# A change to a kernel

A Trainium2 kernel in raw Bass. Each change is traced through the code before it is run; then its result is given, and at the end why.

## The inputs

From the reference program:

~~~python
kernel_name = 'mk_gnn_resnorm_d4_gnn_r32_3bca52'
~~~

The reference program's inputs, by name, type and shape:

~~~text
x: float32 [3125, 128]
src: int32 [100000]
dst: int32 [100000]
edge_attr_16: float32 [100000, 16]
edge_attr_32: float32 [100000, 32]
edge_type_9: int32 [100000]
L0_gnn_Wl1: float32 [128, 128]
L0_gnn_bl1: float32 [128]
L0_gnn_Wr1: float32 [128, 128]
L0_gnn_Wl2: float32 [128, 128]
L0_gnn_bl2: float32 [128]
L0_gnn_Wr2: float32 [128, 128]
L1_gnn_W_msg: float32 [128, 128]
L1_gnn_b_msg: float32 [128]
L1_gnn_edge_embed: float32 [9, 128]
L1_gnn_W_ih: float32 [384, 128]
L1_gnn_W_hh: float32 [384, 128]
L1_gnn_b_ih: float32 [384]
L1_gnn_b_hh: float32 [384]
L2_gnn_vn_emb: float32 [1, 128]
L2_gnn_conv_edge_w: float32 [3, 16, 128]
L2_gnn_conv_edge_b: float32 [3, 128]
L2_gnn_conv_w1: float32 [3, 128, 256]
L2_gnn_conv_b1: float32 [3, 256]
L2_gnn_conv_w2: float32 [3, 256, 128]
L2_gnn_conv_b2: float32 [3, 128]
L2_gnn_bn_gamma: float32 [3, 128]
L2_gnn_bn_beta: float32 [3, 128]
L2_gnn_vn_w1: float32 [2, 128, 256]
L2_gnn_vn_b1: float32 [2, 256]
L2_gnn_vn_g1: float32 [2, 256]
L2_gnn_vn_be1: float32 [2, 256]
L2_gnn_vn_w2: float32 [2, 256, 128]
L2_gnn_vn_b2: float32 [2, 128]
L2_gnn_vn_g2: float32 [2, 128]
L2_gnn_vn_be2: float32 [2, 128]
L3_gnn_Wl0: float32 [128, 128]
L3_gnn_bl0: float32 [128]
L3_gnn_Wr0: float32 [128, 128]
L3_gnn_br0: float32 [128]
L3_gnn_We0: float32 [32, 128]
L3_gnn_att0: float32 [4, 32]
L3_gnn_b0: float32 [128]
L3_gnn_g0: float32 [128]
L3_gnn_be0: float32 [128]
L3_gnn_Wl1: float32 [128, 128]
L3_gnn_bl1: float32 [128]
L3_gnn_Wr1: float32 [128, 128]
L3_gnn_br1: float32 [128]
L3_gnn_We1: float32 [32, 128]
L3_gnn_att1: float32 [4, 32]
L3_gnn_b1: float32 [128]
L3_gnn_g1: float32 [128]
L3_gnn_be1: float32 [128]
L3_gnn_Wl2: float32 [128, 128]
L3_gnn_bl2: float32 [128]
L3_gnn_Wr2: float32 [128, 128]
L3_gnn_br2: float32 [128]
L3_gnn_We2: float32 [32, 128]
L3_gnn_att2: float32 [1, 128]
L3_gnn_b2: float32 [128]
L3_gnn_g2: float32 [128]
L3_gnn_be2: float32 [128]
~~~

## The kernel

This version passes the check below. Parts that the changes do not touch are left out, as marked.

~~~python
import concourse.bass as bass
from concourse import mybir
from contextlib import ExitStack
F32, I32 = mybir.dt.float32, mybir.dt.int32
ALU, ACT, AX = mybir.AluOpType, mybir.ActivationFunctionType, mybir.AxisListType
P = 128
D = 128
N, E = 3125, 100000
TILES = -(-N // P)
NP = TILES * P
CH = 4
GE = CH * P
GROUPS = -(-E // GE)
CHUNKS = GROUPS * CH
EP = GROUPS * GE
STEPS = GROUPS + TILES - 1
RING = 8
PEEL = 12
NSG = STEPS + 4
NSP = STEPS + 12
BF16, F16 = mybir.dt.bfloat16, mybir.dt.float16
TYPES = 9
CROWS = GROUPS // 2
BIG = 1e30
EPS = 1e-5
INV = (1.0 + EPS) ** -0.5
# ... lines 27 to 32 stand in the diff
BANKS = len(BLOCKS)
assert (STEPS - PEEL) % (2 * RING) == 0 and NSG % (2 * RING) == 0 and CHUNKS % CROWS == 0
VEC_COLS = ["L2_gnn_vn_emb", "L2_gnn_conv_b1", "L2_gnn_conv_b2", "L2_gnn_bn_gamma", "L2_gnn_bn_beta", "L2_gnn_vn_b1",
            "L2_gnn_vn_g1", "L2_gnn_vn_be1", "L2_gnn_vn_b2", "L2_gnn_vn_g2", "L2_gnn_vn_be2", "L1_gnn_b_ih", "L1_gnn_b_hh",
            "L3_gnn_g0", "L3_gnn_be0", "L3_gnn_g1", "L3_gnn_be1"]
VEC_ROWS = (["L0_gnn_bl1", "L0_gnn_bl2", "L3_gnn_g2", "L3_gnn_be2"]
            + [f"L3_gnn_{v}{l}" for l in range(3) for v in ("bl", "br", "att", "b")])
def stages():
    whole = lambda *names: [(*n, False) for n in names]
    pieces = lambda *names: [(*n, True) for n in names]
    def norm(name):
# ... lines 44 to 50 left out
    for l in (1, 2):
        yield from whole(("dve", f"sage {l} edges"))
# ... lines 53 to 57 left out
    yield from whole(("dve", "gru edges"))
# ... lines 59 to 64 left out
    for l in range(3):
        yield from pieces(("pe", f"gin {l} rows"), ("act", f"gin {l} rows out"))
        yield from whole(("dve", f"gin {l} edges"))
# ... lines 68 to 76 left out
    for l in range(3):
        yield from pieces(("pe", f"gat {l} transpose"), ("act", f"gat {l} transposed"), ("pe", f"gat {l} left"),
                          ("dve", f"gat {l} left out"), ("pe", f"gat {l} right"), ("dve", f"gat {l} right out"),
                          ("act", f"gat {l} right part 0"), ("dve", f"gat {l} right rest 1"),
                          ("act", f"gat {l} right part 1"), ("dve", f"gat {l} right rest 2"),
                          ("act", f"gat {l} right part 2"))
        yield from whole(("dve", f"gat {l} edges"))
        yield from norm(f"gat {l}")
    yield from pieces(("dve", "gat 2 affine"), ("act", "gat 2 relu"))
# ... lines 86 to 90 left out
def build(nc, a, out):
    ctx = ExitStack()
    with ctx:
# ... lines 94 to 113 left out
        ident = sb("ident", [P, P])
# ... lines 115 to 120 left out
        ends, endi, past_g = hr[:, 2000:2000 + GROUPS], hr[0:TILES - 1, 2200:2200 + GROUPS].bitcast(I32), \
            hr[:, 2400:2400 + GROUPS]
# ... lines 123 to 129 left out
        step_i = sb("step_i", [1, 3 * NSP], I32)
        tile_i, need_i, slot_i = (step_i[:, k * NSP:(k + 1) * NSP] for k in range(3))
        group_i = sb("group_i", [1, NSP], I32)
        idx_in = xr[:, 0:3 * CHUNKS].bitcast(I32).rearrange("p (k c) -> p k c", k=3)
        packed = w1[:, 0:GROUPS * 16]
# ... lines 135 to 139 left out
        taken_g = sb("taken_g", [1, GROUPS])
        taken_i = sb("taken_i", [1, GROUPS], I32)
# ... lines 142 to 146 left out
        Gall = arena[:, 0:RING * CH * D]
        G = [Gall[:, i * CH * D:(i + 1) * CH * D] for i in range(RING)]
# ... lines 149 to 164 left out
        OHTB = [spare[i // 2][:, i % 2 * 256:(i % 2 + 1) * 256].bitcast(BF16) for i in range(RING)]
        OHB = [spare[RING // 2 + i // 2][:, i % 2 * 256:(i % 2 + 1) * 256].bitcast(BF16) for i in range(RING)]
        msg, lk = spare[RING:RING + 2], spare[RING + 2:RING + 4]
# ... lines 168 to 170 left out
        score = [sb(f"score{i}", [P, 16]) for i in range(4)]
# ... lines 172 to 198 left out
        ps = ctx.enter_context(nc.psum_tensor("ps", [P, 4096], F32))
        def bank(i, n=512, p=P):
            return ps[0:p, 512 * i:512 * i + n]
# ... lines 202 to 205 left out
        pen_rows = nc.dram_tensor("penalty_rows", (GROUPS * 16, P), F32, kind="Internal").ap()
# ... lines 207 to 234 left out
        before = dict(rows=0, listed=0, gathered=[0] * RING)
        def sems(name, *kinds, rows=0):
            d = {k: sem(f"{name}_{k}") for k in ("onehot", "scattered", "added", *kinds)}
            d["gathered"], d["gathered before"] = gathered, list(before["gathered"])
            used = [-(-(GROUPS - q) // RING) for q in range(RING)]
            d["landed"], d["passes before"] = groups_landed, len(EDGES)
            before["gathered"] = [b + 16 * CH * k for b, k in zip(before["gathered"], used)]
            d["listed"], d["listed before"] = lists_made, before["listed"]
            before["listed"] += GROUPS // 2 + 1
            if rows:
                d["edge_data"], d["rows"], d["rows before"] = edge_rows_in, rows, before["rows"]
                before["rows"] += 16 * rows * NSG // RING
            EDGES.append(name)
            return d
# ... lines 249 to 255 stand in the diff
               for l in range(3)]
        ALL = [*GIN, *GAT]
        HEADS = [4, 4, 1]
        def begin(eng, name):
            if TURNS[name]:
                eng.wait_ge(turn, TURNS[name])
            if PIECES[name]:
                for p in range(len(COLS)):
                    eng.wait_ge(piece[p], PIECES[name])
        def by_piece(eng, name):
            assert (name, True) in [s[1:] for s in ORDER]
            eng.wait_ge(turn, TURNS[name])
            for p, (c, w) in enumerate(COLS):
                if PIECES[name]:
                    eng.wait_ge(piece[p], PIECES[name])
                yield p, slice(c, c + w), range(c // P, (c + w) // P)
        STORES = 16 * 4
        PASS_TABLES = (*[f"gin {l} edges" for l in range(3)],
                       *[f"gat {l} edges" for l in range(3)])
        IN_TABLE = {name: STORES + 16 * len(COLS) * (k + 1) for k, name in enumerate(PASS_TABLES)}
        block = ctx.enter_context(nc.Block())
        def held(eng, semaphore, value):
            if not (isinstance(value, int) and value < 1):
                eng.wait_ge(semaphore, value)
        def on(s):
            return not isinstance(s, int) or s >= 0
        def walk(eng, body, ahead=0, rounds=1, each_turn=None):
            for s in range(-ahead, PEEL):
                body(s, s % RING)
            span = rounds * RING
            with eng.Fori(0, (STEPS - PEEL) // span) as j:
                if each_turn:
                    each_turn()
                for k in range(PEEL, PEEL + span):
                    body(j * span + k, k % RING)
        def rows_landed(s, u, S):
            n = S["rows"]
            return (s - u) * (16 * n // RING) + (16 * n + S["rows before"])
        def columns_of(b):
            return slice(BLOCKS[b][0] * P, (BLOCKS[b][-1] + 1) * P)
        @block.sync
        def _(sp):
            sp.dma_start(src_g[:, 0:CHUNKS], a["src_cols"]).then_inc(lists_in, 16)
            sp.dma_start(endi[:, :], a["dst_ends"].to_broadcast([TILES - 1, GROUPS])).then_inc(lists_in, 16)
# ... lines 300 to 312 left out
            def store_turned(s, u):
                row = s * P if isinstance(s, int) else sp.snap(s * P)
                held(sp, onehots_copied, s + 1)
                sp.dma_start(onehots16[bass.ds(row, P), :], turned16[u % 2]).then_inc(onehots_stored[u % 2], 16)
            def edge_rows(S, l_at, depth, parts, then=None):
                sp.wait_ge(stored, IN_TABLE[l_at])
                def load(s, u):
                    g = sp.value_load(group_i[0:1, bass.ds(s, 1)], min_val=0, max_val=GROUPS - 1)
                    held(sp, S["projected"], s - depth + 1)
                    if "scanned" in S:
                        held(sp, S["scanned"], s - depth + 1)
# ... lines 324 to 342 left out
            begin(sp, "sage 1 edges")
# ... lines 344 to 356 left out
            for k, name in enumerate(SUMS):
                begin(sp, name)
                for t in range(TILES):
                    i = k * TILES + t
                    held(sp, summed_up, TILES + i - len(ADJ) + 1 if i >= len(ADJ) else 0)
                    sp.dma_start(ADJ[i % len(ADJ)], adjacency_t[t * P:(t + 1) * P, :]).then_inc(counts_in[i % len(ADJ)], 16)
            for l in range(3):
                store(f"gin {l} rows out", hr, table)
                def gin_parts(g, u, s, l=l):
                    sp.dma_start(ea1[u % 4][0:64, :], a["ea16"][bass.ds(g * 64, 64), :]).then_inc(GIN[l]["edge_data"][u], 16)
# ... lines 367 to 369 left out
                edge_rows(GIN[l], f"gin {l} edges", 4, gin_parts, turned_parts if l == 0 else None)
# ... lines 371 to 375 left out
            for l in range(3):
                store(f"gat {l} left out", hr, table)
                H = HEADS[l]
                begin(sp, f"gat {l} edges")
# ... lines 380 to 382 left out
                def gat_parts(g, u, s, l=l, H=H):
                    sp.dma_start(ea4[u][:, :], a["ea32"][bass.ds(g * P, P), :]).then_inc(GAT[l]["edge_data"][u], 16)
                    sp.dma_start(pn[u][0:CH * H, :],
                                 pen_rows[bass.ds(g * 16, CH * H), :]).then_inc(GAT[l]["edge_data"][u], 16)
                    sp.dma_start(OHTB[u], onehots16[bass.ds(s * P, P), :]).then_inc(GAT[l]["edge_data"][u], 16)
                edge_rows(GAT[l], f"gat {l} edges", 4, gat_parts)
# ... lines 389 to 396 left out
            sp.wait_ge(stored, IN_TABLE["gat 2 edges"] + 16 * len(COLS))
        @block.gpsimd
        def _(pool):
# ... lines 400 to 427 left out
            def order_fields(s):
                g = pool.value_load(group_i[0:1, bass.ds(s, 1)], min_val=0, max_val=GROUPS - 1)
                pool.tensor_copy(fields[:, bass.ds(s * 16, 16)], packed[:, bass.ds(g * 16, 16)]).then_inc(fcopy, 1)
# ... lines 431 to 436 left out
            for S, name in zip(ALL, EDGES):
                pool.wait_ge(stored, IN_TABLE[name])
                def list_rows(k, slot, S=S):
                    pool.tensor_copy(idx8[slot][:, :], src_g[:, bass.ds(k * 2 * CH, 2 * CH)]).then_inc(S["listed"], 1)
# ... lines 441 to 447 left out
                def announce(k, slot, part, S=S):
# ... lines 449 to 451 left out
                    pool.sem_inc(S["landed"], 1)
                def fetch_groups(k, slot, S=S, list_rows=list_rows, fetch_rows=fetch_rows, announce=announce):
                    given_back = S["weighted"] if "weighted" in S else S["projected"]
# ... lines 455 to 458 left out
                    if reused:
                        if slot % 4 == 0:
                            pool.reg_load(taken, taken_i[0:1, bass.ds(k * 2 - RING, RING)])
                        for part in range(2):
                            pool.reg_alu(done[part], taken[slot % 4 * 2 + part], 1, ALU.max)
                        pool.wait_ge(given_back, pool.snap(done[0], min_val=1, max_val=STEPS))
                        pool.sem_inc(pairs_begun, 1)
                    pool.wait_ge(S["listed"], k + (1 + S["listed before"]))
# ... lines 467 to 471 left out
                    if reused:
                        pool.wait_ge(given_back, pool.snap(done[1], min_val=1, max_val=STEPS))
                        pool.sem_inc(pairs_begun, 1)
                    fetch_rows(slot, range(CH, 2 * CH))
                pairs, fetch = GROUPS // 2, fetch_groups
# ... lines 477 to 483 left out
                pool.wait_ge(S["listed"], pairs + 1 + S["listed before"])
# ... lines 485 to 487 left out
        def _(act):
# ... lines 489 to 505 left out
            def order_fields(s):
                g = act.value_load(group_i[0:1, bass.ds(s, 1)], min_val=0, max_val=GROUPS - 1)
                act.copy(fields[:, bass.ds(s * 16, 16)], packed[:, bass.ds(g * 16, 16)]).then_inc(fcopy, 1)
# ... lines 509 to 514 left out
            for t in range(TILES):
                steps = STEPS
                if t < TILES - 1:
                    steps = act.value_load(steps_to_end[t:t + 1, 0:1], min_val=1, max_val=STEPS)
                held(act, counts_out[t % 2], FLUSH * (t // 2))
                for b in range(PARTS):
                    cs = columns_of(b) if b < BANKS else slice(NP, COUNTED)
                    counted = ps[:, cs] if b < BANKS else bank(BANKS, TYPES + 1)
# ... lines 523 to 529 left out
            begin(act, "sage 1 edges")
# ... lines 531 to 552 left out
            out_of_psum("gru transposed", ht, ACT.Identity, bias=vn[:, 0:1])
            for l in range(3):
                out_of_psum(f"gin {l} rows out", hr)
                S = GIN[l]
                begin(act, f"gin {l} edges")
                def rectify(s, u, S=S):
                    act.wait_ge(S["projected"], s + 1)
                    held(act, S["scattered"], s - RING + 1)
                    act.activation(rows[u], bank(2 + u % 2), ACT.Relu).then_inc(S["rectified"], 1)
                def copy_turned(s, u):
                    act.wait_ge(onehots_turned, s + 1)
                    held(act, onehots_stored[u % 2], (s - u % 2) * 8)
                    act.copy(turned16[u % 2], bank(4 + u % 2)).then_inc(onehots_copied, 1)
                def body(s, u, rectify=rectify, copies=l == 0):
                    rectify(s + 1, (u + 1) % RING)
                    if copies and on(s - 1):
                        copy_turned(s - 1, u - 1)
                rectify(0, 0)
                walk(act, body, rounds=13)
# ... lines 572 to 575 left out
                if l < 2:
                    stage(f"gin {l} virtual up out")
                    for k in range(2):
                        v = act.activation(vm[:, k:k + 1], ps[:, 512 * k:512 * k + 1], ACT.Relu,
                                           scale=vs1[:, 2 * l + k:2 * l + k + 1], bias=vb1[:, 2 * l + k:2 * l + k + 1])
                    v.then_inc(turn, 1)
                    stage(f"gin {l} virtual down out")
                    act.activation(vt[:, :], ps[:, 0:1], ACT.Relu, scale=vs2[:, l:l + 1],
# ... lines 584 to 587 left out
                out_of_psum(f"gin {l} down out", w1, ACT.Relu if l < 2 else ACT.Identity,
                            scale=bnv[:, 2 * l:2 * l + 1], bias=bnv[:, 2 * l + 1:2 * l + 2])
            root_of("gin norm root")
            tile_of = [act.alloc_register(f"tile_of_step{u}") for u in range(RING)]
            for l in range(3):
                H = HEADS[l]
                C = D // H
                S = GAT[l]
                if l == 0:
                    out_of_psum("gat 0 transposed", ht)
                else:
                    out_of_psum(f"gat {l} transposed", ht, ACT.Relu, scale=W[f"col_L3_gnn_g{l - 1}"][:, 0:1],
                                bias=W[f"col_L3_gnn_be{l - 1}"][:, 0:1])
                for k in range(3):
                    for p, cs, ts in pieces(f"gat {l} right part {k}"):
                        act.copy(right_parts[:, k, ts.start:ts.stop],
# ... lines 604 to 609 stand in the diff
                    at = act.snap(tile_of[u], min_val=0, max_val=TILES - 1) * (H * (C + 1))
                    held(act, S["added"], s)
                    act.wait_ge(S["scale"], s + 1)
                    for h in range(H):
# ... lines 614 to 620 stand in the diff
                        act.wait_ge(S["max_drop"], s + 1)
                        act.activation(scl[u % 2][:, 0:H], mdif[u % 2][:, 0:H], ACT.Exp).then_inc(S["scale"], 1)
                        act.wait_ge(S["delta"], s + 1)
                        act.activation(fall[:, 0:KH], delta[:, 0:KH], ACT.Relu, scale=-1.0).then_inc(S["fall"], 1)
                        act.wait_ge(S["fall"], s + 1)
                        wt = WT[u % 2][:, 0:KH * (C + 1)].rearrange("p (k c) -> p k c", c=C + 1)
                        act.activation(bank(0, KH), fall[:, 0:KH], ACT.Exp, scale=-1.0)
                        act.activation(wt[:, :, C], fall[:, 0:KH], ACT.Exp, scale=-1.0).then_inc(S["weight"], 1)
                    held(act, S["onehot"], s + AHEAD)
                    for c in range(CH):
                        act.activation(far[:, c * P:(c + 1) * P], iota_d[:, :], ACT.Abs, scale=-1.0,
                                       bias=dloc[:, bass.ds((s + AHEAD) * CH + c, 1)]).then_inc(S["far"], 1)
                    act.wait_ge(S["far"], (s + AHEAD + 1) * CH)
                    held(act, S["scattered"], s)
                    act.activation(OHB[(u + AHEAD) % RING], far, ACT.Relu, scale=-1.0, bias=1.0)
                    act.activation(OH[(u + AHEAD) % RING][:, :], far, ACT.Relu, scale=-1.0,
                                   bias=1.0).then_inc(S["onehot"], 1)
                walk(act, body, AHEAD, rounds=13)
                rescale(STEPS - 1, (STEPS - 1) % RING)
                root_of(f"gat {l} norm root")
            for p, cs, _ in pieces("gat 2 relu"):
# ... lines 642 to 644 left out
        def _(pe):
# ... lines 646 to 651 left out
            def transpose_all(name, x):
                for p, _, ts in pieces(name):
                    for t in ts:
                        m = pe.transpose(ps[:, t * P:(t + 1) * P], x[:, t * P:(t + 1) * P], ident[:, :])
# ... lines 656 to 666 left out
            def scatter(s, u, S):
                if not (isinstance(s, int) and s < 2):
                    pe.wait_ge(S["added"], s - 1)
                for c in range(CH):
                    m = pe.matmul(bank(u % 2, P), rows[u][:, c * D:(c + 1) * D], OH[u][:, c * P:(c + 1) * P],
# ... lines 672 to 674 left out
            pe.matmul(bank(1, GROUPS, 1), ones[0:TILES - 1, 0:1], past_g[0:TILES - 1, :], start=True, stop=True)
            pe.matmul(bank(0, NSP), ones[0:TILES - 1, :], past[0:TILES - 1, :], start=True, stop=True).then_inc(turn, 1)
            begin(pe, "adjacency")
            def count_edges(s, u):
                t = pe.value_load(tile_i[0:1, bass.ds(s, 1)], min_val=0, max_val=TILES - 1)
                pe.wait_ge(edge_onehots, s + 1)
                for b in range(PARTS):
                    pe.wait_ge(bank_copied, t * PARTS + (b + 1))
                    for c in range(CH):
                        to = ps[:, columns_of(b)] if b < BANKS else bank(BANKS, TYPES + 1)
# ... lines 685 to 694 left out
            for t in range(TILES):
                m = pe.transpose(ps[0:TYPES + 1, t * P:(t + 1) * P],
                                 types_of_tile[:, t * (TYPES + 1):(t + 1) * (TYPES + 1)], ident[:, :])
            m.then_inc(turn, 1)
            begin(pe, "sage 1 edges")
            def turn_tile(t):
                if t == 0:
                    pe.wait_ge(counts_in[0], 16)
                for b in range(BANKS):
# ... lines 704 to 707 left out
                    for j in BLOCKS[b]:
                        m = pe.transpose(ps[:, j * P:(j + 1) * P], counted[:, j * P:(j + 1) * P], ident[:, :])
# ... lines 710 to 716 left out
            for t in range(TILES):
# ... lines 718 to 720 left out
                held(pe, sums_out, t)
                sum_tile(bank(BANKS, P), res, by_source[t % 2])
            def sum_rows(name, x):
                begin(pe, name)
                for t in range(TILES):
# ... lines 726 to 728 left out
                    sum_tile(bank(i % 4, P), x, ADJ[i % len(ADJ)])
            for l in (1, 2):
                if l == 2:
                    sum_rows("sage 2 edges", hr)
# ... lines 733 to 735 left out
            sum_rows("gru edges", res)
# ... lines 737 to 744 left out
            need_of, slot_of = ([pe.alloc_register(f"{what}_of_step{u}") for u in range(RING)] for what in ("need", "slot"))
            need = pe.alloc_register("need_of_this_step")
            for l in range(3):
                transpose_all(f"gin {l} rows", ht)
                S = GIN[l]
                begin(pe, f"gin {l} edges")
                def load_steps(s, u):
                    if u % CH == 0:
                        pe.reg_load([of[u + k] for of in (need_of, slot_of) for k in range(CH)],
                                    step_i[0:1, NSP:3 * NSP].rearrange("p (k s) -> p k s", k=2)[:, :, bass.ds(s, CH)])
                def project(s, u, S=S, l=l):
# ... lines 756 to 758 left out
                    pe.matmul(bank(2 + u % 2), ea1[u % 4][:, :], W["L2_conv_edge"][:, l * CH * D:(l + 1) * CH * D],
                              start=True, stop=False)
                def add_rows(s, u, S=S):
                    at = pe.snap(slot_of[u], min_val=0, max_val=(RING - 1) * CH * D)
                    pe.reg_alu(need, need_of[u], 1, ALU.max)
                    pe.wait_ge(S["landed"], pe.snap(need, min_val=1, max_val=GROUPS) + S["passes before"] * GROUPS)
                    pe.matmul(bank(2 + u % 2), ident[:, :], Gall[:, bass.ds(at, CH * D)], start=False,
                              stop=True).then_inc(S["projected"], 1)
                load_steps(0, 0)
                project(0, 0)
                add_rows(0, 0)
                def body(s, u, S=S, load_steps=load_steps, project=project, add_rows=add_rows, turns=l == 0):
                    load_steps(s + 1, (u + 1) % RING)
                    project(s + 1, (u + 1) % RING)
                    pe.wait_ge(S["onehot"], s + 1)
                    pe.wait_ge(S["rectified"], s + 1)
                    scatter(s, u, S).then_inc(S["scattered"], 1)
                    add_rows(s + 1, (u + 1) % RING)
                    if turns:
                        held(pe, onehots_copied, s - 1)
                        for c in range(CH):
                            m = pe.transpose(bank(4 + u % 2)[:, c * P:(c + 1) * P], OH[u][:, c * P:(c + 1) * P], ident[:, :])
                        m.then_inc(onehots_turned, 1)
                walk(pe, body, rounds=13)
# ... lines 783 to 799 left out
            tile_of = [pe.alloc_register(f"tile_of_step{u}") for u in range(RING)]
            for l in range(3):
                H = HEADS[l]
                C = D // H
                KH = CH * H
                S = GAT[l]
                transpose_all(f"gat {l} transpose", res if l == 0 else w1)
                rows_of(f"gat {l} left", ht, W[f"L3_gnn_Wl{l}"][:, :])
                rows_of(f"gat {l} right", ht, W[f"L3_gnn_Wr{l}"][:, :])
                begin(pe, f"gat {l} edges")
                term = [bank(1), bank(2)]
                score_t, scan_back, sums = bank(3, P, KH), bank(4, KH + CH), bank(7, H * (C + 1))
                SR, Y = CH * (H + 1), 2 * H + 1
                found = bank(5, 3 * CH * Y).rearrange("p (c k y) -> p c k y", c=CH, k=3)
                in_parts = parts[:, 0:3 * (SR + H)].bitcast(BF16).rearrange("p (k x half) -> p k x half", k=3,
# ... lines 815 to 831 stand in the diff
                    for c in range(CH):
                        m = pe.matmul(sums, OH[u][:, c * P:(c + 1) * P],
                                      WT[u % 2][:, c * H * (C + 1):(c + 1) * H * (C + 1)],
                                      start=(c == 0), stop=(c == CH - 1))
                    m.then_inc(S["scattered"], 1)
                def look_up(s, u, S=S, H=H, SR=SR, Y=Y, found=found, in_parts=in_parts):
                    pe.wait_ge(S["onehot"], s + 1)
                    pe.wait_ge(S["parts"], s * 4 + 3)
                    held(pe, S["joined"], s)
                    for c in range(CH):
                        m = pe.matmul(found[:, c, :, 0:H + 1], OHB[u][:, c * P:(c + 1) * P],
                                      in_parts[:, :, c * (H + 1):(c + 1) * (H + 1)], start=True, stop=True)
                    if on(s - 1):
                        for c in range(CH):
                            m = pe.matmul(found[:, c, :, H + 1:Y], OHTB[(u - 1) % RING][:, c * P:(c + 1) * P],
                                          in_parts[:, :, SR:SR + H], start=True, stop=True)
                    m.then_inc(S["looked_up"], 1)
                def body(s, u, S=S, KH=KH, project=project, sum_weighted=sum_weighted, look_up=look_up):
                    if on(s + 1):
                        look_up(s + 1, (u + 1) % RING)
                    if on(s - 1):
                        sum_weighted(s - 1, (u - 1) % RING)
                    if on(s + 2):
                        pe.wait_ge(S["scanned"], s + 3)
                        pe.matmul(scan_back, scanned[0:KH + CH, :], ident[0:KH + CH, 0:KH + CH], start=True,
                                  stop=True).then_inc(S["scan_back"], 1)
                    if on(s + 4):
                        project(s + 4, (u + 4) % RING)
                    if on(s + 3):
                        pe.wait_ge(S["score"], s + 4)
                        pe.transpose(score_t, score[(u + 3) % 4][:, 0:KH], ident[:, :]).then_inc(S["score_t"], 1)
                walk(pe, body, AHEAD, rounds=13)
                sum_weighted(STEPS - 1, (STEPS - 1) % RING)
        @block.vector
        def _(dve):
# ... lines 867 to 889 left out
            def norm_out(name, dst, x):
                for p, _, ts in pieces(name):
                    link(dve.reciprocal(rstd[:, ts.start:ts.stop], root[:, ts.start:ts.stop]))
                    for t in ts:
                        ins = dve.tensor_scalar(dst[:, t * D:(t + 1) * D], x[:, t * D:(t + 1) * D], st[:, t, 0:1],
                                                rstd[:, t:t + 1], ALU.subtract, ALU.mult)
                    ins.then_inc(piece[p], 1)
            targets = bank(7, P)
            def one_hot(s, u, S):
                dve.tensor_tensor(OH[u][:, :].rearrange("p (c d) -> p c d", d=P),
                                  dloc[:, bass.ds(s * CH, CH)][:, :, None].to_broadcast([P, CH, P]),
                                  targets[:, None, :].to_broadcast([P, CH, P]), ALU.is_equal).then_inc(S["onehot"], 1)
            def finish(S):
                dve.wait_ge(S["landed"], GROUPS * (1 + S["passes before"]))
# ... lines 904 to 914 left out
            link(dve.tensor_scalar(past_g[0:TILES - 1, :], iota_s[0:TILES - 1, 0:GROUPS], gl[0:TILES - 1, 0:1], None,
# ... lines 916 to 921 left out
            link(dve.tensor_copy(tstep[:, :], bank(0, NSP)))
            link(dve.tensor_tensor(gstep[:, :], iota_s[:, :], tstep[:, :], ALU.subtract))
            link(dve.tensor_scalar(gstep[:, :], gstep[:, :], float(GROUPS - 1), None, ALU.min))
            link(dve.tensor_copy(tile_i[0:1, :], tstep[0:1, :]))
# ... lines 926 to 930 left out
            link(dve.tensor_tensor(taken_g[:, :], bank(1, GROUPS, 1), iota_s[0:1, 0:GROUPS], ALU.add))
# ... lines 932 to 943 left out
            def order_fields(s):
                g = dve.value_load(group_i[0:1, bass.ds(s, 1)], min_val=0, max_val=GROUPS - 1)
                dve.tensor_copy(fields[:, bass.ds(s * 16, 16)], packed[:, bass.ds(g * 16, 16)]).then_inc(fcopy, 1)
# ... lines 947 to 954 left out
            link(dve.tensor_scalar(stays[:, 0:NSP - 1], stays[:, 0:NSP - 1], 0.5, 4 * BIG, ALU.subtract, ALU.mult))
            link(dve.tensor_scalar(tstep[:, :], tstep[:, :], float(P), None, ALU.mult))
# ... lines 957 to 962 left out
            link(dve.tensor_scalar(pv[:, :, 1:P], pv[:, :, 1:P], 1.0, BIG, ALU.subtract, ALU.mult))
# ... lines 964 to 966 left out
            for l in range(3):
                link(dve.tensor_scalar(bnv[:, 2 * l:2 * l + 1], V["bn_gamma"][:, l:l + 1], INV, None, ALU.mult))
                link(dve.tensor_tensor(bnv[:, 2 * l + 1:2 * l + 2], V["conv_b2"][:, l:l + 1], bnv[:, 2 * l:2 * l + 1],
                                       ALU.mult))
                link(dve.tensor_tensor(bnv[:, 2 * l + 1:2 * l + 2], bnv[:, 2 * l + 1:2 * l + 2],
                                       V["bn_beta"][:, l:l + 1], ALU.add))
            for scale, bias, g, b, be in ((vs1, vb1, "vn_g1", "vn_b1", "vn_be1"), (vs2, vb2, "vn_g2", "vn_b2", "vn_be2")):
                link(dve.tensor_scalar(scale[:, :], V[g][:, :], INV, None, ALU.mult))
                link(dve.tensor_tensor(bias[:, :], V[b][:, :], scale[:, :], ALU.mult))
# ... lines 976 to 980 left out
            def edge_onehots_of(s, u):
                held(dve, bank_counted, s * PARTS)
                dve.tensor_tensor(TARGETS[u % 2].rearrange("p (c d) -> p c d", d=P),
                                  dloc[:, bass.ds(s * CH, CH)][:, :, None].to_broadcast([P, CH, P]),
                                  iota_d[:, None, :].to_broadcast([P, CH, P]), ALU.is_equal)
                dve.tensor_tensor(TOHB[u % 2][:, :, 0:TYPES],
                                  fields[:, bass.ds(s * 16 + 12, CH)][:, :, None].to_broadcast([P, CH, TYPES]),
                                  iota_t[:, None, :].to_broadcast([P, CH, TYPES]), ALU.is_equal)
                for c in range(CH):
                    m = dve.tensor_scalar(SOH[u % 2][c], node_ids, fields[:, bass.ds(s * 16 + c, 1)], None, ALU.is_equal)
# ... lines 991 to 1004 left out
            def sums_of(name):
# ... lines 1006 to 1009 left out
                for t in range(TILES):
# ... lines 1011 to 1015 left out
                    summed = bank((first + t - TILES) % 4, P) if first else bank(BANKS, P)
                    dve.tensor_copy(agg[:, t * P:(t + 1) * P], summed).then_inc(sums_out, 1)
# ... lines 1018 to 1030 left out
            for l in (1, 2):
                sums_of(f"sage {l} edges")
                for p, _, ts in pieces(f"sage {l} mean"):
                    for t in ts:
                        cs = slice(t * D, (t + 1) * D)
                        ins = dve.scalar_tensor_tensor(out=w1[:, cs], in0=ps[:, cs], scalar=rdeg[:, t:t + 1],
                                                       in1=W[f"L0_gnn_bl{l}"][:, :], op0=ALU.mult, op1=ALU.add)
# ... lines 1038 to 1044 left out
            sums_of("gru edges")
            for p, cs, _ in pieces("gru hn gated"):
                dve.scalar_tensor_tensor(out=w1[:, cs], in0=ps[:, cs], scalar=V_gru[1][:, 2:3], in1=w1[:, cs],
                                         op0=ALU.add, op1=ALU.mult).then_inc(piece[p], 1)
            for p, cs, _ in pieces("gru in add"):
                dve.tensor_tensor(w1[:, cs], w1[:, cs], ps[:, cs], ALU.add).then_inc(piece[p], 1)
            for p, cs, _ in pieces("gru state"):
                link(dve.tensor_tensor(hr[:, cs], ht[:, cs], w1[:, cs], ALU.subtract))
                link(dve.tensor_tensor(hr[:, cs], hr[:, cs], w2[:, cs], ALU.mult))
                dve.tensor_tensor(hr[:, cs], hr[:, cs], w1[:, cs], ALU.add).then_inc(piece[p], 1)
            for p, cs, ts in pieces("gru norm stats"):
                link(dve.tensor_tensor(w1[:, cs], ps[:, cs], res[:, cs], ALU.add))
                row_stats(p, ts, w1)
            norm_out("gru norm out", res, w1)
            tile_of, need_of, slot_of = ([dve.alloc_register(f"{what}_of_step{u}") for u in range(RING)]
                                         for what in ("tile", "need", "slot"))
            need = dve.alloc_register("need_of_this_step")
            by_step = step_i[0:1, :].rearrange("p (k s) -> p k s", k=3)
            def load_steps(s, u):
                if u % CH == 0:
                    dve.reg_load([of[u + k] for of in (tile_of, need_of, slot_of) for k in range(CH)],
# ... lines 1066 to 1077 stand in the diff
            def add_sums(s, u, S):
                if not (isinstance(s, int) and s < 1):
                    dve.wait_ge(S["added"], s)
                dve.wait_ge(S["scattered"], s + 1)
                w = agg[:, bass.ds(tile_at(u) * P, P)]
                dve.tensor_tensor(w, w, bank(u % 2, P), ALU.add).then_inc(S["added"], 1)
            for l in range(3):
                S = GIN[l]
                stage(f"gin {l} edges")
                link(dve.memset(agg[:, 0:NP], 0.0))
                link(dve.tensor_copy(targets, iota_d[:, :]))
# ... lines 1089 to 1091 left out
                load_steps(0, 0)
                one_hot(0, 0, S)
                def body(s, u, S=S):
                    load_steps(s + 1, (u + 1) % RING)
                    one_hot(s + 1, (u + 1) % RING, S)
                    add_sums(s, u, S)
                walk(dve, body, rounds=13)
# ... lines 1099 to 1118 left out
            for l in range(3):
                H = HEADS[l]
                C = D // H
                KH = CH * H
                HC = H * (C + 1)
                S = GAT[l]
                for p, cs, ts in pieces(f"gat {l} left out"):
                    dve.tensor_tensor(tiled(hr[:, cs]), tiled(ps[:, cs]), per_row(f"L3_gnn_bl{l}", len(ts)),
                                      ALU.add).then_inc(piece[p], 1)
                for p, cs, ts in pieces(f"gat {l} right out"):
                    dve.tensor_tensor(tiled(w1[:, cs]), tiled(ps[:, cs]), per_row(f"L3_gnn_br{l}", len(ts)),
                                      ALU.add).then_inc(piece[p], 1)
                for k in (1, 2):
                    for p, cs, ts in pieces(f"gat {l} right rest {k}"):
                        dve.tensor_tensor(tiled(w1[:, cs]), tiled(w1[:, cs]),
                                          right_parts[:, k - 1, ts.start:ts.stop], ALU.subtract).then_inc(piece[p], 1)
                stage(f"gat {l} edges")
                link(dve.memset(agg[:, 0:TILES * HC], 0.0))
                link(dve.memset(sval[:, KH:KH + H], -BIG))
                link(dve.memset(scanned[:, :], 2 * BIG))
                term = [bank(1), bank(2)]
                score_t, scan_back, sums = bank(3, P, KH), bank(4, KH + CH), bank(7, HC)
# ... lines 1141 to 1143 left out
                found = bank(5, 3 * CH * Y).rearrange("p (c k y) -> p c y k", c=CH, k=3)
# ... lines 1145 to 1151 left out
                def join(s, u):
                    dve.wait_ge(S["looked_up"], s + 1)
                    known = slice(0, Y if on(s - 1) else H + 1)
                    dve.tensor_reduce(of_chunk[:, :, known], found[:, :, known, :], AX.X,
                                      ALU.add).then_inc(S["joined"], 1)
                def chunk_max(s, u):
                    so = of_chunk
                    dve.wait_ge(S["joined"], s + 1)
                    dve.scalar_tensor_tensor(out=by_chunk(sval[:, 0:KH]), in0=so[:, :, H:H + 1].to_broadcast([P, CH, H]),
                                             scalar=-BIG, in1=so[:, :, 0:H], op0=ALU.add,
                                             op1=ALU.min).then_inc(S["chunk_max"], 1)
                def new_max(s, u):
                    held(dve, S["kept"], s)
                    dve.wait_ge(S["chunk_max"], s + 1)
                    dve.tensor_reduce(mnew, sval[:, 0:KH + H].rearrange("p (c h) -> p h c", c=CH + 1), AX.X,
# ... lines 1167 to 1171 left out
                def rest_of_parts(s, u):
                    dve.wait_ge(S["parts"], s * 4 + 2)
                    dve.tensor_tensor(parts[:, 2 * X:3 * X], parts[:, X:2 * X], high_half(parts[:, X:2 * X]),
                                      ALU.subtract).then_inc(S["parts"], 1)
                def max_drop(s, u):
                    dve.wait_ge(S["parts"], s * 4 + 5)
                    dve.tensor_tensor(mdif[u % 2][:, 0:H], sval[:, KH:KH + H], mnew,
                                      ALU.subtract).then_inc(S["max_drop"], 1)
                def keep_max(s, u):
                    dve.wait_ge(S["max_drop"], s + 1)
                    dve.tensor_scalar(sval[:, KH:KH + H], mnew, stays[:, bass.ds(s, 1)], -BIG, ALU.min,
# ... lines 1183 to 1190 stand in the diff
                    dve.tensor_tensor_scan(out=scanned[0:KH, :], data0=pn[u][0:KH, :], data1=score_t, initial=-BIG,
# ... lines 1192 to 1199 stand in the diff
                                      term[u % 2].rearrange("p (c f) -> p c f", f=D), att[:, None, :].to_broadcast([P, CH, D]), ALU.mult).then_inc(S["attended"], 1)
                def sum_scores(s, u):
                    dve.wait_ge(S["attended"], s + 1)
                    dve.tensor_reduce(by_chunk(score[u % 4][:, 0:KH], True),
                                      lk[u % 2].rearrange("p (c h k) -> p c h k", c=CH, h=H), AX.X,
                                      ALU.add).then_inc(S["score"], 1)
                def below_max(s, u):
                    dve.wait_ge(S["joined"], s + 2)
                    dve.tensor_tensor(by_chunk(delta[:, 0:KH]), by_chunk(score[u % 4][:, 0:KH], True),
                                      of_chunk[:, :, H + 1:Y], ALU.subtract).then_inc(S["delta"], 1)
                def seg_rhs(s, u):
                    lst = last[:, bass.ds(s * CH, CH)]
                    dve.wait_ge(S["scan_back"], s + 1)
                    dve.tensor_tensor(by_chunk(parts[:, 0:SR]), by_chunk(scan_back, True),
                                      lst[:, :, None].to_broadcast([P, CH, H + 1]), ALU.mult).then_inc(S["parts"], 1)
                def take_sums(s, u):
                    w = agg[:, bass.ds(tile_at(u) * HC, HC)]
                    dve.wait_ge(S["rescaled"], s + 1)
                    dve.wait_ge(S["scattered"], s + 1)
                    dve.tensor_tensor(w, w, sums, ALU.add).then_inc(S["added"], 1)
                def weigh(s, u):
                    dve.wait_ge(S["weight"], s + 1)
                    wt = WT[u % 2][:, 0:KH * (C + 1)].rearrange("p (k c) -> p k c", c=C + 1)
                    dve.tensor_tensor(wt[:, :, 0:C],
                                      rows_of_step(u).rearrange("p (k c) -> p k c", c=C),
                                      bank(0, KH)[:, :, None].to_broadcast([P, KH, C]), ALU.mult).then_inc(S["weighted"], 1)
                closing = [(attend, 3), (seg_rhs, 2), (chunk_max, 1), (sum_scores, 3), (new_max, 1), (take_sums, -1),
                           (split_parts, 2), (weigh, 0), (rest_of_parts, 2)]
# ... lines 1228 to 1237 stand in the diff
                walk(dve, body, AHEAD, rounds=13)
                for work, k in closing:
                    work(STEPS - 1 + k, (STEPS - 1 + k) % RING)
                take_sums(STEPS - 1, (STEPS - 1) % RING)
                for k, more in (("projected", 4), ("onehot", AHEAD),
                                ("score_t", 3), ("scan_back", 2)):
                    dve.wait_ge(S[k], STEPS + more)
                finish(S)
                av = agg[:, 0:TILES * HC].rearrange("p (t h c) -> p t h c", h=H, c=C + 1)
                for p, cs, ts in pieces(f"gat {l} norm stats"):
                    at = slice(ts.start, ts.stop)
                    rd = rden[:, at, 0:H]
                    link(dve.tensor_scalar(rd, av[:, at, :, C], 1e-30, None, ALU.max))
                    link(dve.reciprocal(rd, rd))
                    for h in range(H):
                        ins = dve.tensor_tensor(tiled(w1[:, cs])[:, :, h * C:(h + 1) * C], av[:, at, h, 0:C],
                                                rden[:, at, h:h + 1].to_broadcast([P, len(ts), C]), ALU.mult)
# ... lines 1255 to 1257 left out
                norm_out(f"gat {l} norm out", w1, w1)
            for p, cs, ts in pieces("gat 2 affine"):
                link(dve.tensor_tensor(tiled(w1[:, cs]), tiled(w1[:, cs]), per_row("L3_gnn_g2", len(ts)), ALU.mult))
# ... lines 1261 to 1266 left out
def kernel(**inputs):
# ... lines 1268 to 1283 left out
    host["dst_ends"] = dst[GE - 1:EP:GE].reshape(1, GROUPS)
# ... lines 1285 to 1320 left out
~~~

## The check

Each version is built for the chip and then run in the instruction-level simulator with its race detector on. The run must end, and the outputs must be finite and agree with the reference within bounds. A version can fail by a data race, a semaphore race, a deadlock, NaN or inf, wrong values, a read of memory that it has not written, or a refusal by the build. The simulator fills memory that was never written with NaN and refuses most reads of bytes that still belong to an earlier tile. The race detector takes semaphore waits and drains, with what follows from them, as order. Queue order serves between TensorE's matmuls and transposes, except in the row-tile case below; on another engine it does not order a compute instruction's write after an earlier compute instruction's read, whatever the distance. It also counts as data races, when nothing orders them, two engines on one PSUM bank and 32-partition quadrant, reads included; two matmuls from different row tiles of one tiling mode into one bank and quadrant; and two Pool instructions in which different Q7 cores both read or both write the same 16 partitions, the cores being counted from each operand's start partition. A wait on an engine's compute instruction covers its earlier compute instructions. Most reads of SBUF or PSUM bytes last written under another tensor's name are refused, padding included.

## Change 1, to the kernel above

~~~diff
--- before.py
+++ after.py
@@ -27,6 +27,7 @@
 COLS = [(a, min(512, NP - a)) for a in range(0, NP, 512)]
 DVE_SHARE, ACT_SHARE = 72, 96
 AHEAD = 7
+EARLY, LATE = slice(0, 256), slice(256, 512)
 HALF = NP // 2
 COUNTED = NP + TYPES + 1
 BLOCKS = [range(4 * b, min(4 * b + 4, TILES)) for b in range(-(-TILES // 4))]
@@ -249,7 +250,7 @@
         EDGES = []
         SUMS = ("sage 2 edges", "gru edges")
         GIN = [sems(f"gin {l} edges", "projected", "rectified", rows=1) for l in range(3)]
-        GAT = [sems(f"gat {l} edges", "projected", "summed", "leaky", "attended", "score",
+        GAT = [sems(f"gat {l} edges", "projected", "fifth", "summed", "leaky", "attended", "score",
                     "score_t", "scanned", "scan_back", "parts", "looked_up", "joined", "chunk_max",
                     "max_drop", "kept",
                     "far", "scale", "delta", "fall", "weight", "weighted", "rescaled", rows=3)
@@ -604,6 +605,7 @@
                                  w1[:, cs].rearrange("p (t f) -> p t f", f=D)).then_inc(piece[p], 1)
                 begin(act, f"gat {l} edges")
                 act.wait_ge(stored, IN_TABLE[f"gat {l} edges"])
+                term = [bank(1), bank(2)]
                 def rescale(s, u, S=S, H=H, C=C):
                     if u == 0:
                         act.reg_load(tile_of, tile_i[0:1, bass.ds(s, RING)])
@@ -614,7 +616,14 @@
                         w = agg[:, bass.ds(at + h * (C + 1), C + 1)]
                         m = act.activation(w, w, ACT.Identity, scale=scl[u % 2][:, h:h + 1])
                     m.then_inc(S["rescaled"], 1)
-                def body(s, u, S=S, H=H, C=C, KH=CH * H, rescale=rescale):
+                def fifth_of(s, u, S=S):
+                    act.wait_ge(S["projected"], s + 1)
+                    held(act, S["leaky"], s - 1)
+                    act.activation(msg[u % 2][:, LATE], term[u % 2][:, LATE], ACT.Identity,
+                                   scale=0.2).then_inc(S["fifth"], 1)
+                def body(s, u, S=S, H=H, C=C, KH=CH * H, rescale=rescale, fifth_of=fifth_of):
+                    if on(s + 3):
+                        fifth_of(s + 3, (u + 3) % RING)
                     if on(s - 1):
                         rescale(s - 1, (u - 1) % RING)
                     if on(s):
@@ -815,17 +824,22 @@
                                                                             half=2)[:, :, :, 1]
                 def project(s, u, S=S, l=l):
                     if u == 0:
-                        pe.reg_load(tile_of, tile_i[0:1, bass.ds(s, RING)])
+                        pe.reg_load([*tile_of, *need_of, *slot_of],
+                                    step_i[0:1, :].rearrange("p (k s) -> p k s", k=3)[:, :, bass.ds(s, RING)])
                     t = pe.snap(tile_of[u], min_val=0, max_val=TILES - 1)
+                    at = pe.snap(slot_of[u], min_val=0, max_val=(RING - 1) * CH * D) + LATE.start
                     right = [xrb[:, bass.ds(t * (3 * D) + k * D, D)] for k in range(3)]
                     pe.wait_ge(S["edge_data"][u], rows_landed(s, u, S))
                     held(pe, S["attended"], s - 1)
                     pe.matmul(term[u % 2], ea4[u], W[f"L3_gnn_We{l}"][:, :], start=True, stop=False)
                     for c in range(CH):
                         for k in range(3):
-                            m = pe.matmul(term[u % 2][:, c * D:(c + 1) * D], OHTB[u][:, c * P:(c + 1) * P],
-                                          right[k], start=False, stop=(c == CH - 1 and k == 2))
-                    m.then_inc(S["projected"], 1)
+                            pe.matmul(term[u % 2][:, c * D:(c + 1) * D], OHTB[u][:, c * P:(c + 1) * P],
+                                      right[k], start=False, stop=False)
+                    pe.reg_alu(need, need_of[u], 1, ALU.max)
+                    pe.wait_ge(S["landed"], pe.snap(need, min_val=1, max_val=GROUPS) + S["passes before"] * GROUPS)
+                    pe.matmul(term[u % 2][:, LATE], ident[:, :], Gall[:, bass.ds(at, LATE.stop - LATE.start)],
+                              start=False, stop=True).then_inc(S["projected"], 1)
                 def sum_weighted(s, u, S=S, H=H, C=C):
                     pe.wait_ge(S["weighted"], s + 1)
                     held(pe, S["added"], s)
@@ -1066,12 +1080,9 @@
                                  by_step[:, :, bass.ds(s, CH)])
             def tile_at(u):
                 return dve.snap(tile_of[u], min_val=0, max_val=TILES - 1)
-            def rows_of_step(u):
+            def rows_of_step(u, cs=slice(0, CH * D)):
                 at = dve.snap(slot_of[u], min_val=0, max_val=(RING - 1) * CH * D)
-                return Gall[:, bass.ds(at, CH * D)]
-            def rows_of_step(u):
-                at = dve.snap(slot_of[u], min_val=0, max_val=(RING - 1) * CH * D)
-                return Gall[:, bass.ds(at, CH * D)]
+                return Gall[:, bass.ds(at + cs.start, cs.stop - cs.start)]
             def needed_by(u):
                 dve.reg_alu(need, need_of[u], 1, ALU.max)
                 return dve.snap(need, min_val=1, max_val=GROUPS)
@@ -1183,8 +1194,8 @@
                                       ALU.max).then_inc(S["kept"], 1)
                 def add_terms(s, u):
                     dve.wait_ge(S["landed"], needed_by(u) + S["passes before"] * GROUPS)
-                    dve.wait_ge(S["projected"], s + 1)
-                    dve.tensor_tensor(msg[u % 2], rows_of_step(u), term[u % 2],
+                    dve.wait_ge(S["fifth"], s + 1)
+                    dve.tensor_tensor(msg[u % 2][:, EARLY], rows_of_step(u, EARLY), term[u % 2][:, EARLY],
                                       ALU.add).then_inc(S["summed"], 1)
                 def scan(s, u):
                     dve.wait_ge(S["score_t"], s + 1)
@@ -1192,8 +1203,10 @@
                                            op0=ALU.add, op1=ALU.max).then_inc(S["scanned"], 1)
                 def leak(s, u):
                     dve.wait_ge(S["summed"], s + 1)
-                    dve.scalar_tensor_tensor(out=term[u % 2], in0=msg[u % 2], scalar=0.2, in1=msg[u % 2], op0=ALU.mult,
-                                             op1=ALU.max).then_inc(S["leaky"], 1)
+                    dve.scalar_tensor_tensor(out=term[u % 2][:, EARLY], in0=msg[u % 2][:, EARLY], scalar=0.2,
+                                             in1=msg[u % 2][:, EARLY], op0=ALU.mult, op1=ALU.max)
+                    dve.tensor_tensor(term[u % 2][:, LATE], term[u % 2][:, LATE], msg[u % 2][:, LATE],
+                                      ALU.max).then_inc(S["leaky"], 1)
                 def attend(s, u):
                     dve.wait_ge(S["leaky"], s + 1)
                     dve.tensor_tensor(lk[u % 2].rearrange("p (c f) -> p c f", f=D),
@@ -1228,10 +1241,10 @@
                 begins = [(add_terms, 3), (max_drop, 0), (scan, 2), (keep_max, 0), (join, 1), (leak, 3), (below_max, 0)]
                 def body(s, u):
                     for work, k in closing:
+                        if work == weigh and on(s + 3):
+                            load_steps(s + 3, (u + 3) % RING)
                         if on(s - 1 + k):
                             work(s - 1 + k, (u - 1 + k) % RING)
-                        if work == weigh and on(s + 3):
-                            load_steps(s + 3, (u + 3) % RING)
                     for work, k in begins:
                         if on(s + k):
                             work(s + k, (u + k) % RING)
~~~

### Trace

1. Hunks in order.
 - Constants: `EARLY` = columns 0..255, `LATE` = 256..511.
 - Semaphores: `fifth` joins each GAT pass.
 - ACT: `fifth_of` reads `term` (banks 1 and 2), columns LATE, and writes `msg` LATE. It runs at s+3, first in the body.
 - PE `project`: loads 24 registers, waits `landed`, and adds Gall LATE through `ident`. `projected` moves to that matmul.
 - DVE helper: the duplicate `rows_of_step` goes and a column range is added.
 - DVE `add_terms`: covers EARLY only and waits `fifth` instead of `projected`.
 - DVE `leak`: two instructions, EARLY and LATE.
 - DVE body: `load_steps(s + 3)` moves from after `weigh` to before it.

2. Sizes. GROUPS = 196, TILES = 25, STEPS = 220, NSP = 232. `rounds=13` gives span 104, so the loop runs (220-12)/104 = 2 trips. Named GAT semaphores per pass are 22 kinds + 3 = 25, so 75 over three passes. GIN adds 15. The change adds 3; the full total cannot be formed, and the hardware has 256.

3. Does the 24-register load match its order? `[*tile_of, *need_of, *slot_of]` reads `step_i` as [1, 3, 8] at s. Rows k = 0, 1, 2 are tile, need and slot by `tile_i, need_i, slot_i`. The load is at u = 0 (s = 0, 8, ..., 216), and project runs to 223, so the last read ends at 224 of 232. `need_of`, `slot_of` and `need` are allocated on PE before the GIN loop. DVE loads 12 registers this way and PE's GIN pass 8. The Trainium skill does not say whether 24 is too many for one load, so this stays a small build risk.

4. PSUM accumulation. `start=True` on all 512 columns of bank 1 or 2 clears the bits and overwrites. The twelve one-hot matmuls then add, and the last one adds `ident`.T @ Gall on LATE. The Trainium skill's PSUM page says a matmul without first_mm adds where the bit is set; the first matmul set all 512 columns. `stop` stands only on the matmul of LATE; before the change it stood only on that of columns 384..511 while 0..383 were read too, and last_mm has no effect on the chip. The new matmul is fp32 with N = 256, inside one bank, and uses the same operands as GIN's `add_rows`.

5. Values. EARLY: msg = rows + term, then max(0.2 msg, msg), as before. LATE: term already includes rows, msg = 0.2 term, and leak takes max(term, msg). Both are leaky ReLU. The rows are not counted twice, because `add_terms` adds only EARLY. Offset `at + 256` with width 256 stays inside the slot.

6. Is Gall read before landing, or overwritten under PE? PE waits `landed` ≥ max(need, 1) + passes*196, as DVE and GIN do. Pool reuses a slot after `weighted`. Before weigh(s), DVE ran add_terms(s), which waited `fifth` s+1, and ACT had waited `projected` s+1. The PE read is therefore before the refill. Tail projects 220..223 are covered by DVE's wait for `projected` ≥ 224 before `finish`.

7. `msg` LATE written by ACT against DVE reads. `held(act, S["leaky"], s - 1)`: for s = 2 it waits leaky ≥ 1, which is leak(0), the last reader of msg[0]. For s = 3, leaky ≥ 2; for s = 100, leaky ≥ 99, i.e. leak(98), same parity. The increment is on leak's second instruction and covers the first. On the read side, leak(s) follows add_terms(s), which waited `fifth` s+1. Nothing there is unordered.

8. Bank 1/2 sharing between engines. PE starts project(s) after `attended` ≥ s-1, i.e. attend(s-2), the last user of that bank. ACT reads after `projected` s+1. DVE touches the bank only after `fifth` s+1, so ACT's and DVE's reads do not overlap. Example s = 5, bank 2: attend(3) → project(5) → fifth(5) → add_terms(5) → leak(5) → attend(5) → project(7). ACT's earlier read, fifth(3), precedes attend(3) through summed and leaky. The projected wait dropped from DVE is thus carried by ACT.

9. DVE on its own memory. leak's LATE instruction reads one PSUM tensor and one SBUF tensor, which is allowed, and updates term in place. attend waits `leaky` and so sees both halves. add_terms(s) rewrites msg EARLY after attend(s-2) waited leaky s-1, which orders it after leak(s-2)'s read.

10. Does moving `load_steps` clobber a register still needed? In body s with s+3 a multiple of 4, it replaces registers of steps s-5..s-2. take_sums works on s-2, but stands before `weigh` in `closing`, so its `tile_of` is read first. For s = 13: load 16..19 replaces 8..11; take_sums(11) has run, and weigh(12) uses slot register 4, untouched. At s = -3 the load is for step 0, before add_terms(0).

11. Deadlock: can PE stall at project(s+3) in its body s-1 while Pool wants `weighted`? DVE can finish body s-1 and the closing part of body s. seg_rhs(s+1) needs scan_back s+2, issued by PE body s-1 before project. take_sums(s-2) needs scattered s-1, also before project, and rescaled s-1 from ACT body s-1. weigh(s-1) needs weight(s-1), whose delta needs join(s), fed by look_up(s), first in PE body s-1. So `weighted` reaches s, the same count as when DVE's add_terms(s+3) was the blocker. The fetch condition is not tighter. The announce lines are left out.

12. Does ACT in front close a cycle? In body s, fifth_of(s+3) needs project(s+3) of PE body s-1, which needs attend(s+1) in DVE body s-1. Earlier in that PE body, scan_back needs scan(s+1) in DVE body s-1, behind add_terms(s+2), whose fifth heads ACT body s-1 and needs PE body s-2. Also weigh(s-2) needs ACT body s-2. Everything points backwards. At the start, PE project(0) runs at s = -4 and ACT fifth_of(0) at s = -3, with one-hots 0..3 already made. SP's load(s+3) needs projected and scanned ≥ s, earlier work.

13. Tail. ACT's last is fifth_of(222), count 223; DVE's add_terms(222) waits 223. PE's last project(223) needs attended ≥ 222, attend(221). Closing attend(222) needs leak(222), run in body 219. project(223) needs the `need` entry of step 223. Its computation is in unprinted lines; the group index is clipped at GROUPS-1.

14. Weighing. No fault follows from the printed lines. The riskiest new access is PE's read of Gall LATE against Pool's refill, closed by `dve.wait_ge(S["fifth"], s + 1)` ahead of weigh. Remaining doubt is the 24-register load and the earlier `landed` wait. The forecast is that the version passes.

Verdict before the run: it passes the check (chance of passing: 85 in 100).

### Result

The version passed the check. It also gave the right result on a Trainium2 chip.

## Why change 1 passed

A near version failed with a data race:

~~~text
PsumBankConflict: PSUM bank conflict (core 0): Activation READ(ps) and the earlier DVE WRITE(ps) both use PSUM bank 1, partitions 0-31, and nothing orders them: the earlier instruction is DVE instruction #3467 and engine Activation is only synchronized with DVE instructions through #3461.
[cut]
~~~

From that version to this one:

~~~diff
--- before.py
+++ after.py
@@ -1195,5 +1195,5 @@
                 def add_terms(s, u):
                     dve.wait_ge(S["landed"], needed_by(u) + S["passes before"] * GROUPS)
-                    dve.wait_ge(S["projected"], s + 1)
+                    dve.wait_ge(S["fifth"], s + 1)
                     dve.tensor_tensor(msg[u % 2][:, EARLY], rows_of_step(u, EARLY), term[u % 2][:, EARLY],
                                       ALU.add).then_inc(S["summed"], 1)
@@ -1206,5 +1206,4 @@
                     dve.scalar_tensor_tensor(out=term[u % 2][:, EARLY], in0=msg[u % 2][:, EARLY], scalar=0.2,
                                              in1=msg[u % 2][:, EARLY], op0=ALU.mult, op1=ALU.max)
-                    dve.wait_ge(S["fifth"], s + 1)
                     dve.tensor_tensor(term[u % 2][:, LATE], term[u % 2][:, LATE], msg[u % 2][:, LATE],
                                       ALU.max).then_inc(S["leaky"], 1)
~~~

The easiest break is the PSUM bank that ACT and DVE now share. `fifth_of` has ACT read `term[u % 2][:, LATE]`, while DVE reads and then overwrites `term[u % 2][:, EARLY]`. The columns differ, but bank 1 or 2 is the same, on all partitions. The deciding rule is a skill page's and the check's own: two engines may not touch one bank and 32-partition quadrant unordered, whichever columns they use, reads included.

`dve.wait_ge(S["fifth"], s + 1)` at the head of `add_terms` closes it. DVE's first touch of the bank in step s comes after ACT's read has finished. `fifth_of` itself waits `projected` s + 1, so the dropped wait on PE still holds through ACT. For reuse, `project` waits `attended` s - 1 before it writes the bank again.

In the near version `add_terms` waited `landed` and `projected` but not `fifth`, and `fifth` was awaited between the two instructions of `leak`. The EARLY write of `term` stood ahead of that wait. The message reports an Activation READ against an earlier DVE WRITE in bank 1, DVE #3467, with ACT synchronized only through #3461. The pair is likely `fifth_of`'s read and that EARLY write; the message does not name the lines. The EARLY read in `add_terms` was exposed too, though this message reports a write.

The trace in hindsight. The forecast was right. Step 8 decided it: it follows bank 2 at s = 5 from attend(3) through project, fifth, add_terms and leak, and sees that ACT carries the dropped `projected` wait. Step 14 instead named PE's read of Gall LATE as the riskiest access, closed by the same `fifth` wait; the near run shows the bank as the sharper risk.

The pass settles that the 24-register load of step 3 builds, that the semaphores of step 2 fit, and that the `landed` wait of step 11 does not hang. Step 3's register doubt was a guess. Step 11 rested partly on the left-out announce lines, and step 13 on the unprinted `need` entry of step 223.

To carry over. When half of a PSUM tile's work moves to another engine, check that one engine's access to the bank is finished before the other's first read or write of it; disjoint columns do not help, and a wait placed after the first write is too late.
